# A change to a kernel

A Trainium2 kernel in Tile. Each change is traced through the code before it is run; then its result is given, and at the end why.

## The inputs

From the reference program:

~~~python
kernel_name = 'mk_cond_seq_d4_seqx_r2_1ec00c'
~~~

The reference program's inputs, by name, type and shape:

~~~text
x: float32 [8, 512, 512]
condB_dt: float32 [8]
itok_B_34_63: int32 [8]
fside_Bx16xSxS_0: float32 [8, 16, 512, 512]
itok_B_0_7: int32 [8]
condB_safetyscore: float32 [8]
mask_Bx1xSxS_bk0: bool [8, 1, 512, 512]
L0_cond_A_grid: float32 [2, 512, 512]
L0_cond_B_grid: float32 [3, 512, 512]
L1_cond_W_ada: float32 [512, 1024]
L1_cond_b_ada: float32 [1024]
L1_cond_Wq: float32 [512, 512]
L1_cond_bq: float32 [512]
L1_cond_Wk: float32 [512, 512]
L1_cond_bk: float32 [512]
L1_cond_Wv: float32 [512, 512]
L1_cond_bv: float32 [512]
L1_cond_Wo: float32 [512, 512]
L1_cond_bo: float32 [512]
L1_cond_W1: float32 [512, 2048]
L1_cond_b1: float32 [2048]
L1_cond_W2: float32 [2048, 512]
L1_cond_b2: float32 [512]
L1_cond_g2: float32 [512]
L1_cond_beta2: float32 [512]
L2_cond_Wi: float32 [8, 512, 2048]
L2_cond_bi: float32 [8, 2048]
L2_cond_Wo: float32 [8, 2048, 512]
L2_cond_bo: float32 [8, 512]
L2_cond_gamma: float32 [8, 512]
L2_cond_beta: float32 [8, 512]
L3_cond_U: float32 [512, 32]
L3_cond_V: float32 [512, 32]
L3_cond_safety_bias: float32 [512]
L3_cond_gate_w1: float32 [128, 512]
L3_cond_gate_b1: float32 [128]
L3_cond_gate_w2: float32 [1, 128]
L3_cond_gate_b2: float32 [1]
L3_cond_resp_w: float32 [512, 32]
L3_cond_resp_b: float32 [512]
~~~

## The kernel

This version passes the check below. Parts that the changes do not touch are left out, as marked.

~~~python
import math
from contextlib import ExitStack
import numpy as np
import concourse.bass as bass
import concourse.tile as tile
from concourse import mybir
from concourse.masks import make_identity
from concourse._compat import with_exitstack
F32 = mybir.dt.float32
BF16 = mybir.dt.bfloat16
I32 = mybir.dt.int32
U8 = mybir.dt.uint8
# ... lines 13 to 15 left out
PSUM = bass.MemoryType.PSUM
NB = 8
S = 512
D = 512
P = 128
R = 4
NH = 16
HD = 32
FF = 2048
NJ = FF // P
KC = D // P
RK = 32
NEG = -1.0e30
QSCALE = 1.0 / math.sqrt(HD)
# ... lines 30 to 33 left out
def fused_kernel(ctx: ExitStack, tc: tile.TileContext, a: dict):
    nc = tc.nc
    const = ctx.enter_context(tc.tile_pool(name="const", bufs=1))
    small = ctx.enter_context(tc.tile_pool(name="small", bufs=4))
    xp = ctx.enter_context(tc.tile_pool(name="xp", bufs=1))
# ... lines 39 to 48 left out
    def x_home(b):
        return xp.tile([P, R, D], F32, name=f"x{b}", tag=f"x{b % 4}", bufs=1)
    xt = {0: x_home(0)}
    wo8 = ctx.enter_context(tc.tile_pool(name="w8", bufs=1))
# ... lines 53 to 58 left out
    def layernorm(dst, src, eps, tag, pin=lambda i: i):
        n = len(src)
        st = small.tile([P, n, 6], F32, name=f"{tag}_st", tag=f"{tag}_st")
        mv = small.tile([P, n, 2], F32, name=f"{tag}_mv", tag=f"{tag}_mv")
        for r in range(n):
            pin(nc.vector.bn_stats(st[:, r, :], src[r]))
            pin(nc.vector.bn_aggr(mv[:, r, :], st[:, r, :]))
        rs = rstd_of(mv[:, :, 1], eps, n, tag, pin)
        for r in range(n):
            pin(
                nc.vector.tensor_scalar(
                    dst[r], src[r], mv[:, r, 0:1], rs[:, r : r + 1], ALU.subtract, ALU.mult
                )
            )
    wada = [
        xp.tile([P, KC, D], F32, name=f"wada{h}", tag=f"x{2 + h}", bufs=1) for h in range(2)
# ... lines 75 to 80 left out
    ep = ctx.enter_context(tc.tile_pool(name="emb", bufs=1))
# ... lines 82 to 113 left out
    def embed(ps):
        pe = ps.tile([P, 2 * KC, NB], F32, name="pe")
# ... lines 116 to 135 left out
    dram = ctx.enter_context(tc.tile_pool(name="x1_dram", bufs=1, space=bass.MemoryType.DRAM))
# ... lines 137 to 153 left out
    grid = grid_stage(
        tc, a, const, small, dram, xt[0], mhalf, ident, load_wada, load_w, load_rows, embed,
        embed_bias, embed_out,
    )
    io = ctx.enter_context(tc.tile_pool(name="io", bufs=1, reuse_waits="tile"))
# ... lines 159 to 164 left out
    x1d = [dram.tile([P, R, D], F32, name=f"x1d_{b}") for b in range(NB)]
    first = attention_stage(
        tc, a, small, dram, xp, xt, x_home, x1d, grid, ident, sc1, shift, io, wo8, w, (bqk, bvc, bo),
        g2, mhalf, load_w, load_late,
    )
    mlp_stage(tc, a, small, xp, io, wo8, x1d, ident, eidx, sigs, layernorm, rstd_of, phalf, wl3, g2, b1, first)
# ... lines 171 to 176 left out
def grid_stage(
    tc, a, const, small, dram, x, mhalf, ident, load_wada, load_w, load_rows, embed,
    embed_bias, embed_out,
):
    nc = tc.nc
    pin = tc.keep_in_program_order
# ... lines 183 to 186 left out
    def mm(out, lhsT, rhs, start, stop):
        pin(nc.tensor.matmul(out, lhsT=lhsT, rhs=rhs, start=start, stop=stop))
    with ExitStack() as ctx:
        cp = ctx.enter_context(tc.tile_pool(name="coef", bufs=1))
        gp = ctx.enter_context(tc.tile_pool(name="edge", bufs=1))
        ps = ctx.enter_context(tc.tile_pool(name="l0_ps", bufs=1, space=PSUM))
# ... lines 193 to 204 left out
        N = n * len(blocks)
# ... lines 206 to 210 left out
        def rows_in(t, src, r=slice(0, R)):
            nc.sync.dma_start(t[:, r, :], src.rearrange("(p r) j -> p r j", r=R)[:, r, :])
        with tc.tile_pool(name="raw", bufs=1) as rp:
# ... lines 214 to 219 left out
            def edge_cols(k):
                lo, hi = max(0, W * k - 1), min(D, W * k + W + 1)
                return slice(lo, hi), slice(lo - W * k + 1, hi - W * k + 1)
            for i, k in enumerate(blocks):
# ... lines 224 to 230 left out
            halves = slice(0, 2), slice(2, 4)
# ... lines 232 to 248 left out
            for i, k in enumerate(blocks):
                c, u = edge_cols(k)
                pin(nc.gpsimd.dma_start(fe[n * i : n * i + n, :, u], a["edge_f"][:, :, c]))
            for i in range(4):
                pec = ps.tile([N, 3, W + 2], F32, name=f"pec_{i}", tag="pec", bufs=2)
                mm(
# ... lines 255 to 266 left out
        wp = ctx.enter_context(tc.tile_pool(name="l0", bufs=1, reuse_waits="tile"))
        acc = [ps.tile([P, D], F32, name=f"l0_{r}") for r in range(R)]
        def add(rows, side=0, sign=0, first=False, last=False):
            for r in (0, 3, 1, 2):
                o = r + side
                turn = 1 + o // R if o in (-1, R) else 1
                mm(acc[r], zi[:, sign, turn : turn + P], rows(o % R), first, last)
# ... lines 274 to 280 left out
        hg = ps.tile([P, 2, 2, 3], F32, name="hg")
        for i in range(2):
            for k, (r, turn) in enumerate(((R - 1, 0), (0, 2))):
                mm(
# ... lines 285 to 294 left out
        for i, (u, v) in enumerate(
            ((ga[:, :, 1:5], gb[:, :, 0:4]), (gb[:, :, 508:512], ga[:, :, 509:513]))
        ):
            for k, w in enumerate((u, v)):
# ... lines 299 to 317 left out
        ):
            coefs[m] = dram.tile([S + 2 * o, D], F32, name=f"coef_{m}")
            pin(
                nc.gpsimd.dma_start(
                    coefs[m][o : o + S, :].rearrange("(p r) j -> p r j", r=R), w
# ... lines 323 to 326 left out
            if m in "qg":
                pin(nc.gpsimd.dma_start(coefs[m][S + 1 : S + 2, :], w[P - 1 : P, R - 1, :]))
        gab = const.tile([P, R, 2, 4], F32, name="gab")
        tab = small.tile([P, R, 4], F32, name="tab", tag="tab", bufs=1)
        for i, (u, v, o) in enumerate(((ca, cb, 0), (cb, ca, 508))):
            for k, c in enumerate((u, v)):
# ... lines 333 to 340 left out
        for i, (o, w) in enumerate(((0, (-3.0, 3.0, -1.0)), (509, (1.0, -3.0, 3.0)))):
            for k in range(3):
                for dst, src in (
                    (gte[:, 1 : R + 1, i, k : k + 1], b2[:, :, o + k : o + k + 1]),
                    (gte[:, 0 : R + 2 : R + 1, i, k : k + 1], hgs[:, :, i, k : k + 1]),
                ):
                    pin(nc.gpsimd.tensor_scalar_mul(dst, src, w[k]))
# ... lines 348 to 366 left out
        C = slice(1, W + 1)
        ends = ((slice(0, n), 0), (slice(2 * n, 3 * n), 1))
# ... lines 369 to 378 left out
        pp = gp.tile([N, 3, W], F32, name="pp")
        tt(pp, ec[:, 0:3, C], fe[:, 0:3, C], ALU.mult)
        stt(pp, te, -0.5, pp, ALU.mult, ALU.add)
# ... lines 382 to 384 left out
        stt(se, pp[:, 0, :], 3.0, pp[:, 2, :], ALU.mult, ALU.add)
        stt(se, pp[:, 1, :], -4.0, se, ALU.mult, ALU.add)
# ... lines 387 to 394 left out
        for p, i in ends:
            cols = (slice(1, 5), slice(W - 3, W + 1))[i]
# ... lines 397 to 408 left out
        pe = embed(ps)
# ... lines 410 to 429 left out
        xed = dram.tile([n, D], F32, name="xed")
        for i, k in enumerate(blocks):
# ... lines 432 to 450 left out
def attention_stage(
    tc, a, small, dram, xp, xt, x_home, x1d, grid, ident, sc1, shift, io, wo8, w, rows,
    g2, mhalf, load_w, load_late,
):
    nc = tc.nc
    with ExitStack() as ctx:
        wp = ctx.enter_context(tc.tile_pool(name="aw", bufs=1, reuse_waits="tile"))
        pp = ctx.enter_context(tc.tile_pool(name="ap", bufs=2, reuse_waits="tile"))
        ps = ctx.enter_context(tc.tile_pool(name="a_ps", bufs=1, space=PSUM, reuse_waits="tile"))
        pin = tc.keep_in_program_order
        def mm(out, lhsT, rhs, start, stop):
            pin(nc.tensor.matmul(out, lhsT=lhsT, rhs=rhs, start=start, stop=stop))
        def tp(out, src):
            pin(nc.tensor.transpose(out, src, ident))
        bqk, bvc, bo = rows
        bvr = io.tile([P, KC, P], F32, name="bvr", tag="v0", bufs=2)
        def add_bv():
            pb = ps.tile([P, D], F32, name="pb", tag="m")
            for k in range(KC):
                mm(pb, bvr[:, k, :], w["Wo"][:, k, :], k == 0, k == KC - 1)
            pin(nc.vector.tensor_tensor(bo, pb, bo, ALU.add))
        mask, x1s, x1t, qs, ks, vs, cts = {}, {}, {}, {}, {}, {}, {}
        def mask_in(b, r):
            mu = pp.tile([P, S], U8, name=f"mu_{b}_{r}", tag="mu", bufs=2)
            pin(nc.sync.dma_start(mu, a["mask"][b, 0].rearrange("(p r) k -> r p k", r=R)[r]))
            mask[b, r] = mu
        def mask_out(b, r):
            m = pp.tile([P, S], BF16, name=f"mk_{b}_{r}", tag=f"mk{r}", bufs=1)
            pin(nc.scalar.activation(m, mask[b, r], AF.Copy, scale=NEG))
            mask[b, r] = m
        def x1_in(b, c):
            tag, bufs = ("tr", 2) if b or c < 2 else (f"s{c}", 1)
            tr = ps.tile([P, R, P], F32, name=f"xtr_{b}_{c}", tag=tag, bufs=bufs)
            for r in range(R):
                tp(tr[:, r, :], xt[b][:, r, c * P : (c + 1) * P])
            if c % 2 == 0:
                x1t[b] = io.tile([P, 2, S], F32, name=f"x1_{b}_{c}", tag="x1", bufs=2)
            t = x1t[b][:, c % 2, :]
            tv, trv = t.rearrange("f (p r) -> f p r", r=R), tr.rearrange("f r p -> f p r")
            g, h = sc1[:, c, b : b + 1], shift[:, c, b : b + 1]
            if c % 2:
                pin(nc.scalar.activation(tv, trv, AF.Identity, bias=h, scale=g))
# ... lines 493 to 498 left out
        def x1_back(b, r):
            tr = ps.tile([P, KC, P], F32, name=f"xb_{b}_{r}", tag="tr", bufs=2)
            for c in range(KC):
                tp(tr[:, c, :], x1s[b, c][:, r::R])
            pin(
                nc.vector.tensor_tensor(
                    xt[b][:, r, :], tr.rearrange("p c f -> p (c f)"), bo, ALU.add
                )
            )
        def block(out, lhsT, rhs):
            def half(h):
                for k in (2 * h, 2 * h + 1):
                    mm(out, lhsT(k), rhs(k), k == 0, k == KC - 1)
            return half
        def q_block(b, c, tag="m"):
            pr = ps.tile([P, S], F32, name=f"pq_{b}_{c}", tag=tag)
            half = block(
                pr, lambda k: w["Wq"][:, k, c * P : (c + 1) * P], lambda k: x1s[b, k]
            )
            yield half(0)
            yield half(1)
            t = pp.tile([P, S], F32, name=f"qt_{b}_{c}", tag="qt")
            pin(
                nc.scalar.activation(
                    t.rearrange("f (r p) -> f r p", r=R), pr.rearrange("f (p r) -> f r p", r=R),
                    AF.Identity, bias=bqk[:, 0, c : c + 1], scale=QSCALE,
                )
            )
            qs[b, c] = t
        def k_block(b, c, tag="m"):
            pr = ps.tile([P, S], F32, name=f"pk_{b}_{c}", tag=tag)
            half = block(
                pr, lambda k: w["Wk"][:, k, c * P : (c + 1) * P], lambda k: x1s[b, k]
            )
            yield half(0)
            yield half(1)
            t = pp.tile([P, S], F32, name=f"kt_{b}_{c}", tag="kt")
            pin(nc.scalar.activation(t, pr, AF.Identity, bias=bqk[:, 1, c : c + 1]))
            ks[b, c] = t
        def v_block(b, m, tag="m", bufs=1):
            pr = ps.tile([P, D], F32, name=f"pv_{b}_{m}", tag=tag, bufs=bufs)
            half = block(
                pr,
                lambda k: x1s[b, k][:, m * P : (m + 1) * P],
                lambda k: w["Wv"][:, k, :],
            )
            yield half(0)
            yield half(1)
# ... lines 547 to 552 stand in the diff
                o, lambda k: cts[b, k][:, r * P : (r + 1) * P], lambda k: w["Wo"][:, k, :]
            )
            yield half(0)
            yield half(1)
            pin(nc.vector.tensor_tensor(xt[b][:, r, :], o, xt[b][:, r, :], ALU.add))
        gs, later = {}, []
        L, M = slice(0, D - 1), slice(1, D)
        def gv(out, x, y, op):
            pin(nc.vector.tensor_tensor(out, x, y, op))
            gs["last"] = out[:, 0, 0:1] if len(out.shape) == 3 else out[:, 0:1]
        def coef(n, key, p):
            if key == "e":
                t = xt[n][:, 2 * p : 2 * p + 2, :]
            else:
                tag, bufs = ("gq", 2) if key == "q" else ("gc", 3)
                t = pp.tile([P, 2, D], F32, name=f"g{key}_{n}_{p}", tag=tag, bufs=bufs)
            rows, o = grid["coefs"][key], 2 * p
            if key == "g":
                rows = rows[2 : S + 2, :]
            elif key == "q" and p == 2:
                rows, o = rows[2 : S + 2, :], 2
            else:
                rows = rows[0:S, :]
            pin(nc.sync.dma_start(t, rows.rearrange("(p r) j -> p r j", r=R)[:, o : o + 2, :]))
            gs[n, key, p] = t
        def grid_f(n):
            f = pp.tile([P, R + 2, D], F32, name=f"gf_{n}", tag="gf", bufs=1)
            rows = a["x"][n].rearrange("(p r) j -> p r j", r=R)
            pin(nc.sync.dma_start(f[:, 1 : R + 1, :], rows))
            for o, m in ((0, 112), (112, 15)):
                pin(nc.sync.dma_start(f[o + 1 : o + 1 + m, 0, :], rows[o : o + m, R - 1, :]))
                pin(nc.sync.dma_start(f[o : o + m, R + 1, :], rows[o + 1 : o + 1 + m, 0, :]))
            pin(nc.sync.dma_start(f[0:1, 0, :], rows[0:1, 0, :]))
            pin(nc.sync.dma_start(f[P - 1 : P, R + 1, :], rows[P - 1 : P, R - 1, :]))
# ... lines 587 to 598 left out
        def grid_gate(i):
            t = gs.pop("last", None)
# ... lines 601 to 621 left out
        def grid_op(n, op):
            key, p = op[0], int(op[1])
            f = gs[n, "f"]
            rows = slice(2 * p, 2 * p + 2)
# ... lines 626 to 629 left out
            elif key in "egcab":
                o = 2 * p + dict(e=0, g=2).get(key, 1)
                t = gs[n, key, p]
                gv(t, t, f[:, o : o + 2, :], ALU.mult)
            elif key == "w":
                t = gs[n, "q", p]
                gv(t, gs[n, "q", p + 1], t, ALU.subtract)
            elif key in "CG":
                gv(e, e, gs.pop((n, key.lower(), p)), ALU.add)
            elif key == "+":
                gv(e[:, :, L], e[:, :, L], gs[n, "q", p][:, :, M], ALU.add)
            elif key == "-":
                gv(e[:, :, M], e[:, :, M], gs.pop((n, "q", p))[:, :, L], ALU.subtract)
            elif key == "A":
                gv(e[:, :, M], e[:, :, M], gs.pop((n, "a", p))[:, :, L], ALU.add)
            elif key == "B":
                gv(e[:, :, L], e[:, :, L], gs.pop((n, "b", p))[:, :, M], ALU.add)
            elif key == "x":
# ... lines 648 to 660 left out
                later.append(relu)
            elif key == "s":
# ... lines 663 to 669 left out
            elif key == "n":
# ... lines 671 to 675 left out
                def norm():
                    for r in range(2):
                        pin(
                            nc.scalar.activation(
                                e[:, r, :], e[:, r, :], AF.Identity, bias=sh[:, r : r + 1],
                                scale=rs[:, r : r + 1],
                            )
                        )
                later.append(norm)
        GRID = {
            0: "q0 q1", 1: "e0 | w0", 2: "c0 hh C0", 3: "+0", 4: "-0 g0", 5: "G0 |", 6: "a0 A0",
            7: "b0 B0", 8: "x0 q2", 9: "e1 | w1 c1", 10: "C1 +1", 11: "-1 g1", 12: "G1 s0",
            13: "a1 | A1 b1", 14: "B1 x1", 15: "n0 s1", 16: "n1",
        }
        def grid_sums(n, j, late=True, early=True):
            ops = GRID.get(j, "")
            if "|" in ops and not (late and early):
                ops = ops.split("|")[late]
            elif not late:
                ops = ""
            for op in ops.replace("|", "").split():
                if op == "hh":
                    grid_ghosts(n)
                else:
                    grid_op(n, op)
        def grid_pow(n, j):
            if j in (12, 15):
                mv, rs = gs[n, "st"]
                pin(nc.gpsimd.tensor_scalar(rs, mv[:, :, 1], LN_EPS, None, ALU.add))
                pin(nc.gpsimd.tensor_tensor(rs, rs, mhalf[:, 0:2], ALU.pow))
        def grid_step(i, f):
            for n in range(1, NB):
                j = i - (16 * (n - 1) - 8)
                if -2 <= j <= 16:
                    f(n, j)
        head, h0, hT0, wi0 = {}, {}, {}, {}
        def head_load(t):
# ... lines 713 to 720 stand in the diff
            st = small.tile([P, R, 6], F32, name="h0_st", tag="h0_st", bufs=1)
            mv = small.tile([P, R, 2], F32, name="h0_mv", tag="h0_mv", bufs=1)
            for r in range(R):
                pin(nc.vector.bn_stats(st[:, r, :], head["x"][:, r, :]))
                pin(nc.vector.bn_aggr(mv[:, r, :], st[:, r, :]))
            rs = small.tile([P, R], F32, name="h0_r", tag="h0_r", bufs=1)
            pin(nc.gpsimd.tensor_scalar(rs, mv[:, :, 1], LN_EPS, None, ALU.add))
            pin(nc.gpsimd.tensor_tensor(rs, rs, mhalf, ALU.pow))
            sh = small.tile([P, R], F32, name="h0_s", tag="h0_s", bufs=1)
            pin(nc.gpsimd.tensor_tensor(sh, mv[:, :, 0], rs, ALU.mult))
            pin(nc.gpsimd.tensor_scalar(sh, sh, -1.0, None, ALU.mult))
            head["rs"], head["sh"] = rs, sh
        def head_norm(r):
            rs = head["rs"]
            h0[r] = io.tile([P, D], F32, name=f"h0_{r}", tag=f"v{r}", bufs=2)
            pin(
                nc.scalar.activation(
                    h0[r], head["x"][:, r, :], AF.Identity, bias=head["sh"][:, r : r + 1],
                    scale=rs[:, r : r + 1],
                )
            )
        def head_turn(c):
            if c % 2 == 0:
                head["hT"] = io.tile([P, 2, S], F32, name=f"hT0_{c}", tag="x1", bufs=2)
            hT0[c] = head["hT"][:, c % 2, :]
            tr = ps.tile([P, R, P], F32, name=f"h0tr_{c}", tag="m")
            for r in range(R):
                tp(tr[:, r, :], h0[r][:, c * P : (c + 1) * P])
            pin(
                nc.vector.tensor_scalar(
                    hT0[c], tr.rearrange("f r p -> f (r p)"), g2[:, 0, c : c + 1],
                    g2[:, 1, c : c + 1], ALU.mult, ALU.add,
                )
            )
        def grid_early(j):
            grid_sums(1, j)
# ... lines 757 to 764 stand in the diff
                for _ in g:
                    pass
                yield
        def fill(b, t):
            n = b + 1
            jobs = []
            if b and t == 0:
                jobs.append(v_block(b, 3))
            if b == 0:
                if t == 0:
                    homes = (("m", 1), ("tr", 2), ("tr", 2), ("ctx", 1))
                    for m in range(4):
                        jobs.append(v_block(0, m, *homes[m]))
                        jobs.append(grid_early(j) for j in (m + 3,))
                    jobs.append(grid_early(7) for _ in range(1))
                    jobs.append(mask_out(0, r) for r in (2, 3))
                elif t == 1:
                    jobs.append(add_bv() for _ in range(1))
                elif t in (2, 3, 4, 7):
                    jobs.append(x1_back(0, (2, 3, 4, 7).index(t)) for _ in range(1))
            if n == NB:
                if t == 0:
# ... lines 787 to 793 stand in the diff
            elif t in (at_k := (2 if b else 1, 6, 9)):
                jobs.append(k_block(b, at_k.index(t) + 1))
            elif t in (3, 4, 7, 10):
                if b:
                    jobs.append(o_block(b - 1, (3, 4, 7, 10).index(t)))
            elif t == 11:
                jobs.append(q_block(n, 0))
            elif t == 13:
                jobs.append(k_block(n, 0))
            elif t >= 12:
                jobs.append(v_block(n, (12, 14, 15).index(t)))
            if n < NB:
                if t in (9, 10):
                    jobs.append(x1_in(n, c) for c in (2 * t - 18, 2 * t - 17))
                if t in (12, 13, 14, 15):
                    jobs.append(x1_back(n, t - 12) for _ in range(1))
                if t >= 12:
                    jobs.append(mask_out(n, t - 12) for _ in range(1))
                if 11 <= t < 15:
                    jobs.append(mask_in(n, t - 11) for _ in range(1))
            elif t == 8:
                jobs.append(head_stats() for _ in range(1))
            elif t in (10, 11):
                jobs.append(head_norm(r) for r in (2 * t - 20, 2 * t - 19))
            elif t in (13, 15):
                jobs.append(head_turn(c) for c in (t - 13, t - 12))
            for j in jobs:
                yield from j
        bias, ss, sums = {}, {}, {}
        pts, ctxs = {}, {}
        pin(nc.gpsimd.tensor_scalar_mul(bqk[:, 0, :], bqk[:, 0, :], QSCALE))
        def load_bias(b, c, r):
            for u in range(2):
                hp = 2 * c + u
                bt = pp.tile([P, 2, S], F32, name=f"bt_{b}_{r}_{hp}", tag="bt", bufs=8)
                pin(
                    nc.sync.dma_start(
                        bt,
                        a["bias"][b, 2 * hp : 2 * hp + 2].rearrange("h (p r) k -> r p h k", r=R)[r],
                    )
                )
                bias[b, c, r, u] = bt
        def add_mask(b, c, r):
            for u in range(2):
                bt = bias[b, c, r, u]
                pin(
                    nc.gpsimd.tensor_tensor(
                        bt, bt, mask[b, r][:, None, :].to_broadcast([P, 2, S]), ALU.add
                    )
                )
        def scores(b, c, r):
            for i in range(4):
                s = ps.tile([P, S], F32, name=f"s_{b}_{c}_{r}_{i}", tag=f"s{i}")
                o = i * HD
                mm(
                    s, qs[b, c][o : o + HD, r * P : (r + 1) * P], ks[b, c][o : o + HD, :],
# ... lines 850 to 852 left out
            if r == 0:
                sums[b, c] = pp.tile([P, 4, R], F32, name=f"sums_{b}_{c}", tag="sums", bufs=3)
        def softmax(b, c, r, u):
            bt = bias[b, c, r, u]
            for i in range(2):
                h = 2 * u + i
                mn = small.tile([P, 1], F32, name=f"mn_{b}_{c}_{r}_{h}", tag=f"mn{h}")
                pin(
                    nc.vector.tensor_tensor_reduce(
                        bt[:, i, :], ss[h], bt[:, i, :], -1.0, 3.0e38, ALU.add, ALU.min, mn
                    )
                )
                pin(
                    nc.scalar.activation(
                        bt[:, i, :], bt[:, i, :], AF.Exp, bias=mn, scale=-1.0,
                        accum_out=sums[b, c][:, h, r : r + 1],
                    )
                )
        def turned(b, c, r, u):
            bt = bias.pop((b, c, r, u))
            for i in range(2):
                h = 2 * u + i
                if r % 2 == 0:
                    pts[b, c, r // 2, h] = pp.tile(
                        [P, KC, 2, P], F32, name=f"pt_{b}_{c}_{r}_{h}", tag=f"pt{h}", bufs=1
                    )
                pt = pts[b, c, r // 2, h]
                tr = ps.tile([P, KC, P], F32, name=f"tr_{b}_{c}_{r}_{h}", tag="tr", bufs=2)
                for k in range(KC):
                    tp(tr[:, k, :], bt[:, i, k * P : (k + 1) * P])
                t = 4 * c + r
                if b == NB - 1:
                    early = ()
                else:
                    early = range(16)
                if i == 0 and not (u == 0 and t in early):
# ... lines 889 to 894 stand in the diff
            cx = ctxs[b, c]
            p4 = [pts.pop((b, c, g, i)) for i in range(4)]
            for k in range(KC):
                for i in range(4):
                    h = 4 * c + i
                    mm(
                        cx[i * HD : (i + 1) * HD, 2 * g : 2 * g + 2, :],
                        vs[b, k][:, h * HD : (h + 1) * HD], p4[i][:, k, :, :],
                        k == 0, k == KC - 1,
                    )
        rd = [dram.tile([P, RK], F32, name=f"rd_{i}") for i in range(2)]
        def inverse(b, c):
            rs = pp.tile([P, 2, NH], F32, name=f"rs_{b}_{c}", tag="rs", bufs=2)
            sm = sums.pop((b, c)).rearrange("p h r -> p (h r)")
            pin(nc.vector.reciprocal(rs, sm[:, None, :].to_broadcast([P, 2, NH])))
            rt = pp.tile([P, 2 * NH], F32, name=f"rt_{b}_{c}", tag="rt", bufs=2)
            pin(nc.vector.transpose(rt, rs.rearrange("p u x -> p (u x)")))
            d = rd[c % 2]
            pin(nc.sync.dma_start(d, rt))
            rbs = sums["b", b, c] = pp.tile([P, S], F32, name=f"rbs_{b}_{c}", tag="rbs", bufs=1)
            rows = d.rearrange("(a u h r) j -> u h a (r j)", u=2, h=4, r=R)[0]
            for h in range(4):
                pin(
                    nc.sync.dma_start(
                        rbs[h * HD : (h + 1) * HD, :].rearrange("d (a x) -> d a x", x=P),
                        rows[h : h + 1].to_broadcast([HD, P // RK, P]),
                    )
# ... lines 922 to 929 stand in the diff
                    ctxs.pop((b, c)).rearrange("f r (a j) -> f r a j", j=RK),
# ... lines 931 to 937 stand in the diff
        units = [(b, c, r) for b in range(NB) for c in range(KC) for r in range(R)]
        n = len(units)
        mask_in(0, 0)
        grid_loads(1, -2)
        load_bias(*units[0])
        load_w("Wv")
        grid_loads(1, -1)
        mask_in(0, 1)
        load_bias(*units[1])
        load_w("Wo")
        for c in range(KC):
            x1_in(0, c)
        grid_early(0)
        mask_out(0, 0)
        pin(nc.scalar.copy(bvr, bvc[:, :, None].to_broadcast([P, KC, P])))
        add_mask(*units[0])
        drain(q_block(0, 0))
        grid_early(1)
        drain(k_block(0, 0, "ctx"))
        mask_out(0, 1)
        load_bias(*units[2])
        mask_in(0, 2)
        mask_in(0, 3)
        load_late()
        grid_early(2)
        scores(*units[0])
        for i in range(n + 2):
            now = units[i] if i < n else None
            old = units[i - 1] if 1 <= i <= n else None
            two = units[i - 2] if i >= 2 else None
            jobs = fill(now[0], 4 * now[1] + now[2]) if now else iter(())
            grid_gate(i)
            if i + 1 < n:
# ... lines 971 to 993 stand in the diff
                nc.sync.dma_start(x1d[now[0] - 1], xt[now[0] - 1])
            if now and now[0] == NB - 1:
                head_load(4 * now[1] + now[2])
            grid_step(i, lambda n, j: grid_sums(n, j, early=not split))
            grid_step(i, grid_loads)
            if i + 1 < n:
                scores(*units[i + 1])
        for r in range(R):
# ... lines 1002 to 1007 stand in the diff
    H = 256
    NG = 4
    pin = tc.keep_in_program_order
    with ExitStack() as ctx:
        wp = ctx.enter_context(tc.tile_pool(name="fw", bufs=1, reuse_waits="tile"))
        ap = ctx.enter_context(tc.tile_pool(name="fa", bufs=2, reuse_waits="tile"))
        ps = ctx.enter_context(tc.tile_pool(name="f_ps", bufs=2, space=PSUM, reuse_waits="tile"))
        dp = ctx.enter_context(tc.tile_pool(name="x2_dram", bufs=1, space=bass.MemoryType.DRAM))
        x2d = [dp.tile([P, R, D], F32, name=f"x2d_{b}") for b in range(NB)]
        def mm(out, lhsT, rhs, start, stop):
            pin(nc.tensor.matmul(out, lhsT=lhsT, rhs=rhs, start=start, stop=stop))
        def tp(out, src, idn=ident):
            pin(nc.tensor.transpose(out, src, idn))
        def add(out, x, y, op=ALU.add):
            pin(nc.vector.tensor_tensor(out, x, y, op))
        def gadd(out, x, y, op=ALU.add):
            pin(nc.gpsimd.tensor_tensor(out, x, y, op))
        def quad(t, i, j):
            return t[:, 2 * i : 2 * i + 2, H * j : H * j + H]
        n = 2 * RK
        sb = ap.tile([P, D], F32, name="sb", tag="gamma")
        qm = ap.tile([n, D], F32, name="qm", tag="gamma")
        below = wp.tile([n, RK], F32, name="below")
        qbs = {}
        def square(src, other, tag):
            junk = ap.tile([n, D], F32, name=f"junk_{tag}", tag="tmp", bufs=4)
            s = small.tile([n, 1], F32, name=f"{tag}_s", tag=f"{tag}_s")
            pin(nc.vector.tensor_tensor_reduce(junk, src, other, 1.0, 0.0, ALU.mult, ALU.add, s))
            return s
        def inverse_norm(n2):
            d = small.tile([n, 1], F32, name="gs_d", tag="gs_d")
            pin(nc.gpsimd.tensor_tensor(d, n2, phalf[:n], ALU.pow))
            pin(nc.vector.tensor_scalar(d, d, GS_EPS, None, ALU.add))
# ... lines 1041 to 1052 left out
        def gs_b(i):
            qb = qbs.pop(i)
# ... lines 1055 to 1064 left out
        def low_rank(part):
# ... lines 1066 to 1068 left out
            elif part == 1:
                tr = ps.tile([P, KC, n], F32, name="qtr", tag="tr")
                for c in range(KC):
                    tp(tr[:, c, :], qm[:, c * P : (c + 1) * P], ident[:n, :n])
                lr["qd"] = ap.tile([P, KC, n], F32, name="qd", tag="beta", bufs=2)
                pin(nc.vector.tensor_copy(lr["qd"], tr))
            elif part == 2:
                qd = lr["qd"]
                pg = ps.tile([RK, RK], F32, name="pg", tag="tr")
                for c in range(KC):
                    mm(pg, qd[:, c, RK:n], qd[:, c, RK:n], c == 0, c == KC - 1)
                lr["g"] = small.tile([RK, RK], F32, name="gram", tag="gram", bufs=1)
                pin(nc.vector.tensor_copy(lr["g"], pg))
            elif part == 3:
                ph = ps.tile([RK, RK], F32, name="ph", tag="tr")
                mm(ph, lr["g"], qm[0:RK, 0:RK], True, True)
                lr["h"] = small.tile([RK, RK], F32, name="hmat", tag="hmat", bufs=1)
                pin(nc.vector.tensor_copy(lr["h"], ph))
            else:
                pw = ps.tile([P, KC, RK], F32, name="pw", tag="tr")
                for c in range(KC):
                    mm(pw[:, c, :], qm[0:RK, c * P : (c + 1) * P], lr["h"], True, True)
# ... lines 1091 to 1129 left out
        def load_wi(q, g):
            t = xp.tile([P, KC, D], F32, name=f"wi_{q}_{g}", tag=f"x{g}", bufs=1)
# ... lines 1132 to 1156 left out
        def load_extra(q):
# ... lines 1158 to 1166 left out
            for i, n_ in enumerate(("gamma", "beta")):
# ... lines 1168 to 1178 left out
        def norm(q):
# ... lines 1180 to 1190 left out
            for r in range(R):
                pin(
                    nc.scalar.activation(
                        h[r], xs[q][:, r, :], AF.Identity, bias=sh[:, r : r + 1],
# ... lines 1195 to 1199 left out
        def rows32(q, r, src):
# ... lines 1201 to 1204 left out
            pin(
                nc.vector.transpose(
                    blks[q][:, :, :, r, :], src.rearrange("p (c n j) -> p c n j", c=2, j=RK)
# ... lines 1208 to 1210 left out
        def spread(q):
            d = td[q % 2]
            pin(nc.sync.dma_start(d, blks.pop(q).rearrange("p c n r j -> p n c (r j)")))
            src = d.rearrange("(o p) (h m x) -> h m p o x", p=RK, h=2, m=4)
            t = []
            for h in range(2):
                t.append(io.tile([P, 4, 2, R * RK], F32, name=f"bt_{q}_{h}", tag="x1", bufs=2))
                for m in range(4):
                    pin(
                        nc.sync.dma_start(
                            t[h][m * RK : (m + 1) * RK, :, :, :].rearrange("p o c x -> p o (c x)"),
                            src[h, m],
# ... lines 1223 to 1229 left out
        bt = {}
        def turn(q):
            bt[q] = spread(q)
            bts[q] = {c: by_rows(bt[q], c) for c in range(KC)}
        def scale(q, c):
            v = chunk(bt[q], c)
            pin(
                nc.scalar.activation(
                    v, v, AF.Identity, bias=g2[:, 1, c : c + 1], scale=g2[:, 0, c : c + 1]
# ... lines 1239 to 1290 left out
        def run(q, hooks):
            def go(s):
                for f in hooks.get(s, []):
# ... lines 1294 to 1304 left out
            for g in range(NG):
# ... lines 1306 to 1310 left out
                def gelu(i):
                    for k in (2 * i, 2 * i + 1):
                        j = 4 * g + k
                        pin(
                            nc.scalar.activation(
                                acts[g][:, k, :], acts[g][:, k, :], func, bias=bi[:, j : j + 1]
# ... lines 1317 to 1319 left out
                for m, (an, bn) in enumerate(L1):
                    go(7 * g + m)
                    A, B = wss[q, g][an], tbs[q][bn]
                    u = ps.tile([P, 2, H], F32, name=f"u_{q}_{g}_{m}", tag="u", bufs=6)
                    for i in range(2):
                        for k in range(2):
                            mm(
# ... lines 1327 to 1333 left out
                    elif m == 1:
                        add(out[0, 0], p[1], u1)
                    elif m == 2:
# ... lines 1337 to 1340 left out
                    elif m == 3:
                        u3 = ap.tile([P, 2, H], F32, name=f"u3_{q}_{g}", tag="tmp", bufs=4)
                        add(u3, p[3], u2)
                    elif m == 4:
                        add(out[1, 1], p[4], u3)
                        add(u2, p[4], u2)
                    elif m == 5:
                        add(out[1, 0], p[5], u3)
                        gelu(1)
                    elif m == 6:
# ... lines 1351 to 1354 left out
            def second(s, A, B, each=None):
                y = ps.tile([P, 2, H], F32, name=f"y_{q}_{s}", tag="u", bufs=6)
                for g in range(NG):
# ... lines 1358 to 1360 left out
                    for i in range(2):
                        for m in range(2):
                            mm(
# ... lines 1364 to 1401 left out
            else:
                for m in range(2):
                    y = ps.tile([P, H], F32, name=f"y_{q}_52_{m}", tag="u", bufs=6)
                    for g in range(NG):
                        if g % 2 == 0:
                            go(52 + 2 * m + g // 2)
                        for i in range(2):
                            mm(
# ... lines 1410 to 1435 left out
        def tail_spread(q):
            t = spread(q)
            outs[q]["raw"] = t
        def tail_scale(q, c):
# ... lines 1440 to 1445 left out
            pin(
                nc.scalar.activation(
                    v, v, AF.Identity, bias=cols[:, 1, c : c + 1],
# ... lines 1449 to 1452 left out
        def tail_turn(q, rows, cs):
# ... lines 1454 to 1460 left out
            for c in cs:
                tr = ps.tile([P, n_, P], F32, name=f"ytr_{q}_{rows[0]}_{c}", tag="tr")
                for i, r in enumerate(rows):
                    tp(tr[:, i, :], xs[q][:, r, c * P : (c + 1) * P])
                y = ap.tile([P, n_, P], F32, name=f"yT_{q}_{rows[0]}_{c}", tag="tmp", bufs=4)
                pin(
                    nc.scalar.activation(
                        y, tr, AF.Identity, bias=cols[:, 1, c : c + 1],
# ... lines 1469 to 1472 left out
        def tail_feats(q, rows, tag="tr", bufs=2):
            ys = outs[q]["ys"]
            pf = ps.tile([P, P], F32, name=f"pf_{q}_{rows[0]}", tag=tag, bufs=bufs)
            for c in range(KC):
                for i, r in enumerate(rows):
# ... lines 1478 to 1480 left out
                    mm(o, wl3[:, c, :], y, c == 0, c == KC - 1)
            m = slice(rows[0] * RK, (rows[-1] + 1) * RK)
            pin(nc.vector.tensor_copy(outs[q]["ft"][m, :], pf[m, :]))
        def gate(q):
            pooled = outs[q]["pooled"]
            pg = ps.tile([P, 1], F32, name=f"pg_{q}", tag="tr")
            for c in range(KC):
                mm(pg, gw1[:, c, :], pooled[0][:, c : c + 1], c == 0, c == KC - 1)
            h1 = small.tile([P, 1], F32, name=f"h1_{q}", tag="h1")
            pin(nc.vector.tensor_scalar(h1, pg, 1.0 / S, gb1, ALU.mult, ALU.add))
            pin(nc.vector.tensor_scalar(h1, h1, 0.0, None, ALU.max))
            outs[q]["h1"] = h1
        def strength(q, also=None):
            pz = ps.tile([P, 1], F32, name=f"pz_{q}", tag="tr")
            mm(pz, gw2, outs[q]["h1"], True, True)
# ... lines 1496 to 1498 left out
            pin(nc.scalar.activation(st, pz, AF.Sigmoid, bias=gb2))
# ... lines 1500 to 1505 left out
        def tail_sum(q, r):
            ft, m = outs[q]["ft"], slice(r * RK, (r + 1) * RK)
            po = outs[q]["po", r] = ps.tile(
                [P, D], F32, name=f"po_{q}_{r}", tag="u", bufs=6
            )
            mm(po, ft[m, :], rw[m, :], True, True)
# ... lines 1512 to 1525 left out
        def last_row(m, y):
# ... lines 1527 to 1544 left out
            z["tr"] = [
                ps.tile([P, 2, 2, P], F32, name=f"ytr_{q15}_2_{c}", tag="tr") for c in range(2)
# ... lines 1547 to 1549 left out
            for k in range(R):
                po = t["po", k] = ps.tile([P, D], F32, name=f"po_{q15}_{k}", tag="u", bufs=6)
                mm(po, ones[k * RK : (k + 1) * RK, :], rb[k * RK : (k + 1) * RK, :], True, False)
            scaled()
            last_turn(1)
            pg = ps.tile([P, 1], F32, name=f"pg_{q15}", tag="u", bufs=6)
            for c in range(KC):
                mm(pg, gw1[:, c, :], t["pooled"][0][:, c : c + 1], c == 0, False)
            cols, ys = extra[q15][2], []
            pool = small.tile([P, KC], F32, name="z_pool", tag="pool")
            for c in range(KC):
                v = ap.tile([P, 2, P], F32, name=f"yT_{q15}_2_{c}", tag="tmp", bufs=4)
                pin(
                    nc.scalar.activation(
                        v, z["tr"][c // 2][:, c % 2, :, :], AF.Identity, bias=cols[:, 1, c : c + 1],
# ... lines 1565 to 1570 left out
            pf = ps.tile([P, P], F32, name=f"pf_{q15}_2", tag="u", bufs=6)
            for c in range(KC):
                for i in range(2):
                    r = 2 + i
                    mm(
# ... lines 1576 to 1578 left out
                mm(pg, gw1[:, c, :], pool[:, c : c + 1], False, c == KC - 1)
            h1 = small.tile([P, 1], F32, name=f"h1_{q15}", tag="h1")
            pin(nc.scalar.activation(h1, pg, AF.Relu, bias=gb1, scale=1.0 / S))
            pin(nc.scalar.copy(t["ft"][2 * RK :, :], pf[2 * RK :, :]))
            t["h1"] = h1
            def response(*rows):
                for r in rows:
                    m = slice(r * RK, (r + 1) * RK)
                    mm(t["po", r], t["ft"][m, :], rw[m, :], False, True)
# ... lines 1588 to 1597 left out
        def last_turn(m):
            for c in range(KC):
                tp(
                    z["tr"][c // 2][:, c % 2, m, :],
# ... lines 1602 to 1611 left out
        for q in range(NQ):
# ... lines 1613 to 1642 left out
            if q < NB:
                for i, s in enumerate((4, 18, 40, 53) if q else (18, 24, 40, 53)):
# ... lines 1645 to 1649 left out
            if q == NB:
                for i, s in enumerate((5, 11, 14, 16, 20)):
                    at(hooks, s, low_rank, i)
            elif q > NB:
# ... lines 1654 to 1693 left out
def lay_out(i):
# ... lines 1695 to 1700 left out
    arrays = {
# ... lines 1702 to 1704 left out
        "bias": i["fside_Bx16xSxS_0"],
# ... lines 1706 to 1710 left out
        "edge_f": np.concatenate([x[:, :4], x[:, : S - 5 : -1]]),
# ... lines 1712 to 1739 left out
def kernel(**inputs):
# ... lines 1741 to 1748 left out
    aps["out"] = nc.dram_tensor("out_0", (NB, S, D), F32, kind="ExternalOutput").ap()
# ... lines 1750 to 1753 left out
~~~

## The check

Each version is built for the chip and then run in the instruction-level simulator with its race detector on. The run must end, and the outputs must be finite and agree with the reference within bounds. A version can fail by a data race, a semaphore race, a deadlock, NaN or inf, wrong values, a read of memory that it has not written, or a refusal by the build. The simulator fills memory that was never written with NaN and refuses most reads of bytes that still belong to an earlier tile. Tile gives a tile its slot at its first write; tiles of one tag take their slots in the order in which the code first writes them, while other ready work may be reordered; a deadlock over slots is found when the kernel is built. The race detector takes semaphore waits and drains, with what follows from them, as order. Queue order serves between TensorE's matmuls and transposes, except in the row-tile case below; on another engine it does not order a compute instruction's write after an earlier compute instruction's read, whatever the distance. It also counts as data races, when nothing orders them, two engines on one PSUM bank and 32-partition quadrant, reads included; two matmuls from different row tiles of one tiling mode into one bank and quadrant; and two Pool instructions in which different Q7 cores both read or both write the same 16 partitions, the cores being counted from each operand's start partition. A wait on an engine's compute instruction covers its earlier compute instructions. Most reads of SBUF or PSUM bytes last written under another tensor's name are refused, padding included.

## Change 1, to the kernel above

~~~diff
--- before.py
+++ after.py
@@ -547,6 +547,18 @@
             t = io.tile([P, D], F32, name=f"v_{b}_{m}", tag=f"v{m}", bufs=2)
             pin(nc.scalar.copy(t, pr))
             vs[b, m] = t
+            if b >= NB - 2:
+                pin(nc.sync.dma_start(vd[b % 2][m * P : (m + 1) * P, :], t))
+        vd = [dram.tile([S, D], F32, name=f"vd_{i}") for i in range(2)]
+        spread = [(NB - 2, 2), (NB - 2, 3)] + [(NB - 1, c) for c in range(KC)]
+        vrep = {}
+        def v_spread(b, c):
+            i = spread.index((b, c))
+            pool, tag = ((xp, "x0"), (pp, "gf"), (xp, "x1"))[i % 3]
+            t = vrep[b, c] = pool.tile([P, NH, P], F32, name=f"vr_{b}_{c}", tag=tag, bufs=1)
+            src = vd[b % 2].rearrange("(n k) f -> k n f", k=RK)[:, :, c * P : (c + 1) * P]
+            for a_ in range(4):
+                pin(nc.sync.dma_start(t[a_ * RK : (a_ + 1) * RK], src))
         def o_block(b, r, tag="m"):
             o = ps.tile([P, D], F32, name=f"o_{b}_{r}", tag=tag)
             half = block(
@@ -713,8 +725,8 @@
             if t == 1:
                 head["x"] = w8(wo8, "x_0")
                 nc.sync.dma_start(head["x"], x1d[0])
-            if t in (3, 5, 15, 16):
-                g = (3, 5, 15, 16).index(t)
+            if t in (10, 16, 15, 17):
+                g = (10, 16, 15, 17).index(t)
                 wi0[g] = xp.tile([P, KC, D], F32, name=f"w1_{g}", tag=f"x{g}", bufs=1)
                 load_w1(nc, wi0[g], a, g)
         def head_stats():
@@ -757,8 +769,8 @@
             grid_loads(1, j)
         def halves(b):
             for g in (
-                q_block(b, 1), k_block(b, 1), q_block(b, 2), k_block(b, 2), o_block(b - 1, 0),
-                q_block(b, 3), k_block(b, 3), *(o_block(b - 1, r) for r in (1, 2, 3)),
+                q_block(b, 1), k_block(b, 1), o_block(b - 1, 0), q_block(b, 2), k_block(b, 2),
+                *(o_block(b - 1, r) for r in (1, 2, 3)), q_block(b, 3), k_block(b, 3),
             ):
                 next(g)
                 yield
@@ -787,7 +799,7 @@
                     head["fill"] = halves(b)
                 jobs.append(
                     next(head["fill"], None)
-                    for _ in range({0: 2, 7: 2, 8: 2, 11: 2, 12: 2, 13: 0, 14: 2, 15: 0}.get(t, 1))
+                    for _ in range(2 if t < 10 else 0)
                 )
             elif t in (at_q := (1 if b else 0, 5, 8)):
                 jobs.append(q_block(b, at_q.index(t) + 1))
@@ -889,6 +901,40 @@
                     pin(nc.vector.tensor_copy(pt[:, :, r % 2, :], tr))
                 else:
                     pin(nc.scalar.copy(pt[:, :, r % 2, :], tr))
+        def turned32(b, c, r, u):
+            bt = bias.pop((b, c, r, u))
+            for i in range(2):
+                h = 2 * u + i
+                if r == 0:
+                    homes = (f"pt{h}", 1), (("gc", 3), ("gq", 2))[h == 3]
+                    pts[b, c, h] = [
+                        pp.tile([P, 8, R, RK], F32, name=f"t32_{b}_{c}_{h}_{k}", tag=tag, bufs=bufs)
+                        for k, (tag, bufs) in enumerate(homes)
+                    ]
+                for k, t in enumerate(pts[b, c, h]):
+                    pin(
+                        nc.vector.transpose(
+                            t[:, :, r, :],
+                            bt[:, i, 256 * k : 256 * k + 256].rearrange("p (n j) -> p n j", j=RK),
+                        )
+                    )
+        def values32(b, c):
+            homes = ("ctx", 1), ("tr", 2), ("tr", 2), ("m", 1)
+            cx = ctxs[b, c] = [
+                ps.tile([P, P], F32, name=f"cx_{b}_{c}_{q}", tag=tag, bufs=bufs)
+                for q, (tag, bufs) in enumerate(homes)
+            ]
+            v = vrep.pop((b, c))
+            t = [pts.pop((b, c, h)) for h in range(4)]
+            for n in range(NH):
+                for q in range(4):
+                    rows = slice(q * RK, (q + 1) * RK)
+                    for h in range(4):
+                        mm(
+                            cx[q][h * HD : (h + 1) * HD, :], v[rows, n, h * HD : (h + 1) * HD],
+                            t[h][n // 8][rows, n % 8, :, :].rearrange("k r j -> k (r j)"),
+                            n == 0, n == NH - 1,
+                        )
         def values(b, c, g):
             if g == 0:
                 ctxs[b, c] = ps.tile([P, R, P], F32, name=f"ctx_{b}_{c}", tag="ctx")
@@ -922,8 +968,17 @@
                 )
         def divide(b, c):
             rbs = sums.pop(("b", b, c))
-            tag, bufs = (("gq", 2), ("gc", 3))[c // 2] if b == NB - 1 else ("ct", 6)
-            ct = pp.tile([P, S], F32, name=f"ct_{b}_{c}", tag=tag, bufs=bufs)
+            ct = cts[b, c] = pp.tile([P, S], F32, name=f"ct_{b}_{c}", tag="ct", bufs=6)
+            if (b, c) in spread:
+                cv = ct.rearrange("f (r a j) -> f a r j", r=R, j=RK)
+                for q, cx in enumerate(ctxs.pop((b, c))):
+                    x = rbs[:, q * P : (q + 1) * P].rearrange("f (r j) -> f r j", j=RK)
+                    pin(
+                        nc.vector.tensor_tensor(
+                            cv[:, q], cx.rearrange("f (r j) -> f r j", j=RK), x, ALU.mult
+                        )
+                    )
+                return
             pin(
                 nc.vector.tensor_tensor(
                     ct.rearrange("f (r a j) -> f r a j", r=R, j=RK),
@@ -931,7 +986,6 @@
                     rbs.rearrange("f (a r j) -> f r a j", r=R, j=RK), ALU.mult,
                 )
             )
-            cts[b, c] = ct
         def drain(jobs):
             for _ in jobs:
                 pass
@@ -971,23 +1025,36 @@
                 add_mask(*units[i + 1])
             grid_step(i - 1, grid_pow)
             pair = two and two[2] % 2 == 1
-            if pair:
+            split = pair and two[2] == R - 1
+            by32 = old and old[:2] in spread
+            if pair and two[:2] not in spread:
                 values(two[0], two[1], two[2] // 2)
+            elif split:
+                values32(two[0], two[1])
             for u in range(2):
-                if old:
+                if old and not by32:
                     turned(*old, u)
                 if now:
                     softmax(*now, u)
-                while u == 0 and later:
-                    later.pop(0)()
+                if u == 0:
+                    if old and old[2] == R - 1:
+                        inverse(*old[:2])
+                    while later:
+                        later.pop(0)()
+                if split and two[:2] in spread and u == 1:
+                    divide(two[0], two[1])
+                if by32 and u == 1:
+                    turned32(*old, 0)
+                    turned32(*old, 1)
                 next(jobs, None)
-            if old and old[2] == R - 1:
-                inverse(*old[:2])
             drain(jobs)
-            split = pair and two[2] == R - 1
-            if split:
+            if split and two[:2] not in spread:
                 grid_step(i, lambda n, j: grid_sums(n, j, late=False))
                 divide(two[0], two[1])
+            if now and now[0] >= NB - 2:
+                k = 16 * (now[0] - NB + 2) + 4 * now[1] + now[2]
+                if k in (8, 9, 17, 18, 19, 23):
+                    v_spread(*spread[(8, 9, 17, 18, 19, 23).index(k)])
             if i + 3 < n:
                 load_bias(*units[i + 3])
             if now and now[0] and now[1:] == ((2, 3) if now[0] < NB - 1 else (3, 3)):
@@ -1002,6 +1069,7 @@
             drain(o_block(NB - 1, r, ("m", "s0", "s1", "s2")[r]))
         nc.sync.dma_start(x1d[NB - 1], xt[NB - 1])
         head_load(16)
+        head_load(17)
         return wi0, head["x"], hT0
 def mlp_stage(tc, a, small, xp, io, wo8, x1d, ident, eidx, sigs, layernorm, rstd_of, phalf, wl3, g2, b1, first):
     nc = tc.nc
~~~

### Trace

1. The hunks, in order.
   - `v_block` adds a sync DMA of each V tile to DRAM `vd[b % 2]` for b of 6 and 7. `v_spread` loads `vr` tiles [128, 16, 128] into tags `x0`, `gf`, `x1`.
   - `head_load` moves the four weight loads to t = 10, 16, 15, 17 (tags x0 to x3).
   - `halves` reorders its generators, and `fill` takes two steps for each t < 10 and none after.
   - `turned32` transposes on the Vector engine into tags `pt{h}`, `gc`, `gq`. `values32` multiplies into four PSUM tiles with tags `ctx`, `tr`, `tr`, `m`.
   - `divide` gains a spread branch, and `ct` always has tag `ct`.
   - The main loop moves `inverse` into u == 0, puts the spread `divide` into u == 1, and calls `v_spread` at six points.
   - `head_load(17)` is added at the end.

2. Does `vd` hold all rows before each read? Blocks m = 0..2 for b = 7 are queued in b = 6 at t = 12, 14, 15, and m = 3 in b = 7 at t = 0 (unit 112). The first read for b = 7 is `v_spread` at k = 17, unit 113, after `drain(jobs)` of unit 112. For b = 6 the first read is at unit 104 and the last write at unit 96. All 512 rows are written under `vd`'s name, so the reads are covered.

3. Are the `vr` slots free in code order? `x0` receives (6,2) at unit 104, after `x1d[4]` was stored at unit 91. (7,1) follows at 114, after `values32(6,2)` at i = 109. `wi0[0]` follows at unit 122, after `values32(7,1)` at 121.
   `gf` receives (6,3) at 105, after `gf_7` was last used at or before j = 16 (i = 104), and (7,2) at 115 after i = 113. `x1` receives (7,0) at 113 after the `x1d[5]` store at 107, (7,3) at 119 after i = 117, and `wi0[1]` after the loop. A `vr` tile is 16*128*4 = 8192 bytes, the size of an x tile and below the 12288 of `gf`. No slot is asked for before its predecessor's last reader in the code.

4. Do the indices of the 32-wide path agree? The blockwise transpose gives t[q*32 + kk, n, r, j] = P[query (q*32 + j)*4 + r, key n*32 + kk], with n counted over two tiles of 8. `v[rows, n]` holds V row n*32 + kk in each of the four partition groups. So cx[q][h*32 + d, (r j)] sums the same keys over n = 0..15. `cv[:, q]` lands at ct column r*128 + q*32 + j, and `rbs` columns q*128.. are (r j). This matches what `o_block` reads, so the values are consistent.

5. Do different row tiles meet in a PSUM bank? Row tile q comes from partitions q*32, and each q has its own tile: `ctx`, two of `tr`, and `m`. The Trainium skill's PSUM page says the first matmul clears bits over the bank and only the quadrants written, so the four h groups, one quadrant each, stay apart. Within one call of `values32`, all these writes in one bank come from one row tile, so this is closed there.

6. Does moving `inverse` break its inputs? All four `sums` columns of `old` come from `softmax` no later than the iteration before. `rbs` with one buffer is written at i and read by `divide` at i + 1, and the next `inverse` is at i + 4. This holds.

7. What runs between `values32` and the spread `divide`? The four cx tiles are written before the `for u` loop. Their readers are in `if split and two[:2] in spread and u == 1: divide(...)`. In between, u == 0 ends with `next(jobs, None)`. Tag `m` has a single buffer, so any job here that opens an `m` tile waits on TensorE until `divide` has read cx[3]. Could such a job also put a pinned Vector instruction in front of `divide`? Each split iteration has to be run.

8. The split iterations have now at r = 1.
   - Two = (6,2,3): now = (6,3,1), t = 13, b = 6. The first job is `k_block(7, 0)`; u == 0 issues only `half(0)` into `m`. TensorE waits, while Vector goes on through `softmax` to `divide`, and the wait resolves.
   - Two = (6,3,3): t = 1, b = 7. `halves` is at `k_block(7, 1)`; again only the first half precedes `divide`.
   - Two = (7,0,3): t = 5. The steps count t = 0 q1, 1 k1, 2 o0, 3 q2, 4 k2, 5 o1, so this is `o_block(6, 1)`. Its Vector add comes in the second step at u == 1, after `divide`.
   - Two = (7,1,3): t = 9, `k_block(7, 3)`, first half only at u == 0.

9. Two = (7,2,3) is unit 123, so i = 125 and now = (7,3,1), t = 13, n == NB. The fill line gives `range(2 if t < 10 else 0)`, which is empty. The next entry is `elif t in (13, 15): jobs.append(head_turn(c) for c in (t - 13, t - 12))`. Thus the `next(jobs, None)` of u == 0 runs all of `head_turn(0)`.
   It opens `ps.tile([P, R, P], F32, name=f"h0tr_{c}", tag="m")`, issues four transposes, and pins `nc.vector.tensor_scalar(hT0[c], tr..., ...)` to Vector's program order. Only then comes u == 1 with `softmax(now, 1)` and `divide(7, 2)`.

10. The waits at i = 125 can be followed around. `h0tr_0` needs the sole `m` slot, held by `cx_7_2_3`. That slot is released after its last reader, the q = 3 multiply of `divide(7, 2)`. The multiply is pinned on Vector behind the `tensor_scalar` of `head_turn(0)`. The `tensor_scalar` reads `h0tr_0`, whose transposes wait for the slot. The circle is closed: slot, `divide`, `tensor_scalar`, transposes, slot.
    Could the order of first writes rescue it? `cx_7_2_3` is written first by `values32`, pinned on TensorE before the transposes, so it does take the slot first. Both Vector instructions carry `pin`, so they cannot be exchanged.

11. Would the old code have met this? It called `values` into `ctx` only, leaving `m` free for `head_turn`. At t = 15 the iteration is not a spread split (two = (7,3,1)), so that call is harmless. The last split, i = 129, has no `now` and so no jobs.

12. In the weighing, the DRAM path, the slots of `x0`, `gf`, `x1` and the index maps hold. The slot circle at i = 125 is certain on any schedule that keeps the pinned orders, and it appears when slots are assigned, before any run. The forecast is a deadlock over tag `m`, found at build.

Verdict before the run: it deadlocks (chance of passing: 4 in 100).

### Result

The version deadlocked.

~~~text
DeadlockException: Deadlock detected!
Tile w1_3_12036 (needed by I-12037, InstDMACopy from kernel.py::174) is waiting for a slot of tag 'x3' of pool 'xp' (bufs=1); all of that tag's slots are held by x7_7736.
Tile w1_1_12034 (needed by I-12035, InstDMACopy from kernel.py::174) is waiting for a slot of tag 'x1' of pool 'xp' (bufs=1); all of that tag's slots are held by vr_7_3_10822.
Tile wi_1_2_12330 (needed by I-12331, InstDMACopy from kernel.py::174) is waiting for a slot of tag 'x2' of pool 'xp' (bufs=1); all of that tag's slots are held by w1_2_11724.
Tile wi_1_0_12167 (needed by I-12168, InstDMACopy from kernel.py::174) is waiting for a slot of tag 'x0' of pool 'xp' (bufs=1); all of that tag's slots are held by w1_0_11251.
Tile h0tr_0_11613 (needed by I-11614, InstMatmult from kernel.py::464) is waiting for a slot of tag 'm' of pool 'a_ps' (bufs=1); all of that tag's slots are held by cx_7_2_3_11349.
If the tiles on a line above must be live at the same time, raise bufs= for their tag or give some of them another tag.
  line 1818, in kernel: with tile.TileContext(nc) as tc:
~~~

## Trying a fix

Steps 9 and 10 found this: the h0tr_0_11613 line, tag 'm' held by cx_7_2_3_11349, is their circle; the x0 to x3 lines queue behind it. The repair tried opens `h0tr_0` after `divide(7, 2)`: t = 14, no spread split, keeps tags and c order.

~~~diff
--- before.py
+++ after.py
@@ -828,6 +828,6 @@
             elif t in (10, 11):
                 jobs.append(head_norm(r) for r in (2 * t - 20, 2 * t - 19))
-            elif t in (13, 15):
-                jobs.append(head_turn(c) for c in (t - 13, t - 12))
+            elif t in (14, 15):
+                jobs.append(head_turn(c) for c in (2 * t - 28, 2 * t - 27))
             for j in jobs:
                 yield from j
~~~

At i = 126 `divide(7, 2)` already precedes the turns on Vector, so cx[3] releases `m`. Turns 0 and 1 run at t = 14, 2 and 3 at t = 15, before `values32(7, 3)` at i = 129; `h0` is complete by t = 11. No space is added. The w1_1 and w1_3 waits then end after `values32(7, 3)` and the last store. The remaining risk is a race or wrong value that the build failure hid. Chance of passing: 80 in 100.

The patched version passed the check.

The run confirms the cure: with turns 0 and 1 at t = 14, the build orders every tile and the check passes, though not run on a chip. The races and wrong values that the forecast feared did not appear. What is given up is one unit of earliness for those two turns. No further split iteration needs mending: the one at i = 129 has no jobs. No run tested the change's hunks singly.

## Why change 1 failed

A single-buffer tag passes to its next tile only after the last reader of the tile before. If that reader is pinned, on its own engine, behind an instruction that needs the next tile, no order exists. The rule follows from `bufs=1` and `pin` in the code. Before the change `values` wrote only into `ctx`, so `m` stayed free for `head_turn` at t = 13.

On a chip. The build stops while the instructions are being ordered, so no program exists and nothing reaches a chip.

The trace in hindsight. The forecast was right, and by the real cause: steps 9 and 10 decided it. The counts hold on recounting: unit 123 is 112 + 8 + 3, which gives i = 125 and t = 13. Step 8 also holds: its four iterations issue only a first half at u == 0, and at t = 5 the eleventh and twelfth steps of `halves` fall on `o_block(6, 1)`, whose add comes after `divide`. The `gf` claim in step 3 rested partly on left-out lines of the grid code. The pass of the patched version settles the doubts over slots, row tiles and index maps for the checker, since its other lines are unchanged.

To carry over. When a tile takes a slot of a tag that interleaved jobs also use, trace every job between its write and its last reader. Check whether a job there opens a tile of that tag when no slot is free, and pins work that waits for the new tile ahead of that reader on the reader's engine.
